# Earlier release of the attention accumulator banks in the vector engine's per-group attention epilogue (`attend`)

A Trainium2 kernel in raw Bass, reviewed for correctness before it was run.

## The reference

~~~python
import numpy as np
import jax
import jax.numpy as jnp
def _softmax(x, axis=-1):
    return jax.nn.softmax(x, axis=axis)
def _gelu(x):
    return jax.nn.gelu(x, approximate=True)
def _silu(x):
    return jax.nn.silu(x)
def _sigmoid(x):
    return jax.nn.sigmoid(x)
def _layernorm(x, axis=-1, eps=1e-05):
    m = jnp.mean(x, axis=axis, keepdims=True)
    v = jnp.var(x, axis=axis, keepdims=True)
    return (x - m) / jnp.sqrt(v + eps)
def _scatter_add(tgt, idx, src, axis=0):
    return tgt.at[idx].add(src)
def _segment_sum(src, seg, n):
    return jax.ops.segment_sum(src, seg, n)
kernel_name = 'mk_adj_preln_d4_adj_r2_574c8e'
def setup_inputs(seed: int=0):
    np.random.seed(seed)
    _w = jnp.asarray
    def _rec_inputs():
        import jax
        import jax.numpy as jnp
        _gk = jax.random.key(seed)
        x = -9.806e-05 + 1 * jax.random.normal(jax.random.fold_in(_gk, 1), (4096, 128), jnp.float32)
        _w = (1.0 + jnp.arange(4096, dtype=jnp.float32)) ** (-0.5)
        _w = _w / _w.mean()
        _pij = jnp.clip(0.00390625 * _w[:, None] * _w[None, :], 0.0, 1.0)
        _a = jax.random.uniform(jax.random.fold_in(_gk, 2), (4096, 4096)) < _pij
        _a = jnp.logical_or(_a, jnp.eye(4096, dtype=bool))
        _af = _a.astype(jnp.float32)
        adj = _af
        return (x, adj)
    x, adj = _rec_inputs()
    def _L0_gnn_setup():
        import jax, jax.numpy as jnp
        import numpy as np
        N, IN_DIM, OUT_DIM, HEADS = (2048, 128, 32, 4)
        EDGE_PROB = 0.015
        key = jax.random.key(seed)
        k1, k2, k3, k4 = jax.random.split(key, 4)
        x = jax.random.normal(k1, (N, IN_DIM), dtype=jnp.float32)
        adj = (jax.random.uniform(k2, (N, N)) < EDGE_PROB).astype(jnp.float32)
        adj = jnp.maximum(adj, jnp.eye(N, dtype=jnp.float32))
        W = jax.random.normal(k3, (IN_DIM, OUT_DIM * HEADS), dtype=jnp.float32) / np.sqrt(IN_DIM).astype(np.float32)
        a = jax.random.normal(k4, (2 * OUT_DIM,), dtype=jnp.float32) / np.sqrt(2 * OUT_DIM).astype(np.float32)
        return {'x': x, 'adj': adj, 'W': W, 'a': a}
    _L0_gnn_all = _L0_gnn_setup()
    _L0_gnn_in = {k: v for k, v in _L0_gnn_all.items() if k in ('W', 'a')}
    del _L0_gnn_all
    def _L1_gnn_setup():
        import jax, jax.numpy as jnp
        import numpy as np
        key = jax.random.key(seed)
        k1, k2, k3, k4 = jax.random.split(key, 4)
        n, in_dim, out_dim = (8192, 128, 128)
        h = jax.random.normal(k1, (n, in_dim), dtype=jnp.float32)
        adj = jax.random.uniform(k2, (n, n), dtype=jnp.float32)
        W_self = jax.random.normal(k3, (in_dim, out_dim), dtype=jnp.float32) * (1.0 / np.sqrt(in_dim))
        W_neigh = jax.random.normal(k4, (in_dim, out_dim), dtype=jnp.float32) * (1.0 / np.sqrt(in_dim))
        return {'h': h, 'adj': adj, 'W_self': W_self, 'W_neigh': W_neigh}
    _L1_gnn_all = _L1_gnn_setup()
    _L1_gnn_in = {k: v for k, v in _L1_gnn_all.items() if k in ('W_self', 'W_neigh')}
    del _L1_gnn_all
    def _L2_gnn_setup():
        import jax, jax.numpy as jnp
        import numpy as np
        N, DIM = (8192, 128)
        def _gru_cell(x, h, W_ih, W_hh, b_ih, b_hh):
            gi = x @ W_ih.T + b_ih
            gh = h @ W_hh.T + b_hh
            i_r, i_z, i_n = jnp.split(gi, 3, axis=-1)
            h_r, h_z, h_n = jnp.split(gh, 3, axis=-1)
            r = jax.nn.sigmoid(i_r + h_r)
            z = jax.nn.sigmoid(i_z + h_z)
            n = jnp.tanh(i_n + r * h_n)
            return (1.0 - z) * n + z * h
        key = jax.random.key(seed)
        ks = jax.random.split(key, 8)
        states = jax.random.normal(ks[0], (N, DIM), dtype=jnp.float32)
        adj = jax.random.uniform(ks[1], (N, N), dtype=jnp.float32)
        s = 1.0 / np.sqrt(DIM)
        W_msg = jax.random.uniform(ks[2], (DIM, DIM), minval=-s, maxval=s, dtype=jnp.float32)
        b_msg = jax.random.uniform(ks[3], (DIM,), minval=-s, maxval=s, dtype=jnp.float32)
        W_ih = jax.random.uniform(ks[4], (3 * DIM, DIM), minval=-s, maxval=s, dtype=jnp.float32)
        W_hh = jax.random.uniform(ks[5], (3 * DIM, DIM), minval=-s, maxval=s, dtype=jnp.float32)
        b_ih = jax.random.uniform(ks[6], (3 * DIM,), minval=-s, maxval=s, dtype=jnp.float32)
        b_hh = jax.random.uniform(ks[7], (3 * DIM,), minval=-s, maxval=s, dtype=jnp.float32)
        return {'states': states, 'adj': adj, 'W_msg': W_msg, 'b_msg': b_msg, 'W_ih': W_ih, 'W_hh': W_hh, 'b_ih': b_ih, 'b_hh': b_hh}
    _L2_gnn_all = _L2_gnn_setup()
    _L2_gnn_in = {k: v for k, v in _L2_gnn_all.items() if k in ('W_msg', 'b_msg', 'W_ih', 'W_hh', 'b_ih', 'b_hh')}
    del _L2_gnn_all
    def _L3_gnn_setup():
        import jax, jax.numpy as jnp
        import numpy as np
        EPS = 1e-07
        MAX_TANH = 1.0 - 1e-06
        def _norm(v):
            return jnp.maximum(jnp.linalg.norm(v, axis=-1, keepdims=True), EPS)
        def log_map_zero(y):
            n = _norm(y)
            return jnp.arctanh(jnp.clip(n, 0.0, MAX_TANH)) * y / n
        def exp_map_zero(v):
            n = _norm(v)
            return jnp.tanh(n) * v / n
        def h_add(x, y):
            xy = jnp.sum(x * y, axis=-1, keepdims=True)
            x2 = jnp.sum(x * x, axis=-1, keepdims=True)
            y2 = jnp.sum(y * y, axis=-1, keepdims=True)
            num = (1.0 + 2.0 * xy + y2) * x + (1.0 - x2) * y
            den = 1.0 + 2.0 * xy + x2 * y2
            return num / jnp.maximum(den, EPS)
        def h_mul(x, W):
            return exp_map_zero(log_map_zero(x) @ W)
        key = jax.random.key(seed)
        k1, k2, k3, k4 = jax.random.split(key, 4)
        N, F_IN, F_OUT = (4096, 128, 128)
        x = 0.05 * jax.random.normal(k1, (N, F_IN), dtype=jnp.float32)
        a = (jax.random.uniform(k2, (N, N)) < 0.01).astype(jnp.float32)
        adj = a / jnp.maximum(a.sum(axis=1, keepdims=True), 1.0)
        lim_e = np.sqrt(6.0 / (F_IN + F_IN)) * np.sqrt(2.0)
        lim_l = np.sqrt(6.0 / (2 * F_IN + F_OUT)) * np.sqrt(2.0)
        embed = jax.random.uniform(k3, (F_IN, F_IN), minval=-lim_e, maxval=lim_e, dtype=jnp.float32)
        layer = jax.random.uniform(k4, (2 * F_IN, F_OUT), minval=-lim_l, maxval=lim_l, dtype=jnp.float32)
        embed_bias = jnp.zeros((F_IN,), dtype=jnp.float32)
        layer_bias = jnp.zeros((F_OUT,), dtype=jnp.float32)
        return {'x': x, 'adj': adj, 'embed': embed, 'layer': layer, 'embed_bias': embed_bias, 'layer_bias': layer_bias}
    _L3_gnn_all = _L3_gnn_setup()
    _L3_gnn_in = {k: v for k, v in _L3_gnn_all.items() if k in ('embed', 'layer', 'embed_bias', 'layer_bias')}
    del _L3_gnn_all
    return {'x': x, 'adj': adj, 'L0_gnn_W': _L0_gnn_in['W'], 'L0_gnn_a': _L0_gnn_in['a'], 'L1_gnn_W_self': _L1_gnn_in['W_self'], 'L1_gnn_W_neigh': _L1_gnn_in['W_neigh'], 'L2_gnn_W_msg': _L2_gnn_in['W_msg'], 'L2_gnn_b_msg': _L2_gnn_in['b_msg'], 'L2_gnn_W_ih': _L2_gnn_in['W_ih'], 'L2_gnn_W_hh': _L2_gnn_in['W_hh'], 'L2_gnn_b_ih': _L2_gnn_in['b_ih'], 'L2_gnn_b_hh': _L2_gnn_in['b_hh'], 'L3_gnn_embed': _L3_gnn_in['embed'], 'L3_gnn_layer': _L3_gnn_in['layer'], 'L3_gnn_embed_bias': _L3_gnn_in['embed_bias'], 'L3_gnn_layer_bias': _L3_gnn_in['layer_bias']}
def reference(x, adj, L0_gnn_W, L0_gnn_a, L1_gnn_W_self, L1_gnn_W_neigh, L2_gnn_W_msg, L2_gnn_b_msg, L2_gnn_W_ih, L2_gnn_W_hh, L2_gnn_b_ih, L2_gnn_b_hh, L3_gnn_embed, L3_gnn_layer, L3_gnn_embed_bias, L3_gnn_layer_bias):
    import jax
    import jax.numpy as jnp
    def _L0_gnn_ref(x, adj, W, a):
        import jax, jax.numpy as jnp
        import numpy as np
        N, IN_DIM, OUT_DIM, HEADS = (2048, 128, 32, 4)
        EDGE_PROB = 0.015
        n = x.shape[0]
        xp = (x @ W).reshape(n, HEADS, OUT_DIM)
        a_j, a_i = (a[:OUT_DIM], a[OUT_DIM:])
        s_j = jnp.einsum('nhd,d->nh', xp, a_j)
        s_i = jnp.einsum('nhd,d->nh', xp, a_i)
        scale = jnp.float32(1.0 / np.sqrt(OUT_DIM))
        e = (s_i[:, None, :] + s_j[None, :, :]) * scale
        e = e + ((1.0 - adj) * jnp.float32(-1000000000.0))[:, :, None]
        att = jax.nn.softmax(e, axis=1)
        out = jnp.einsum('ijh,jhd->ihd', att, xp)
        return out.reshape(n, HEADS * OUT_DIM)
    def _L1_gnn_ref(h, adj, W_self, W_neigh):
        import jax, jax.numpy as jnp
        import numpy as np
        deg = jnp.clip(jnp.sum(adj, axis=1, keepdims=True), 1.0)
        h_neigh = adj @ h / deg
        return h @ W_self + h_neigh @ W_neigh
    def _L2_gnn_ref(states, adj, W_msg, b_msg, W_ih, W_hh, b_ih, b_hh):
        import jax, jax.numpy as jnp
        import numpy as np
        N, DIM = (8192, 128)
        def _gru_cell(x, h, W_ih, W_hh, b_ih, b_hh):
            gi = x @ W_ih.T + b_ih
            gh = h @ W_hh.T + b_hh
            i_r, i_z, i_n = jnp.split(gi, 3, axis=-1)
            h_r, h_z, h_n = jnp.split(gh, 3, axis=-1)
            r = jax.nn.sigmoid(i_r + h_r)
            z = jax.nn.sigmoid(i_z + h_z)
            n = jnp.tanh(i_n + r * h_n)
            return (1.0 - z) * n + z * h
        agg = adj @ states
        msg = jax.nn.relu(agg @ W_msg.T + b_msg)
        return _gru_cell(msg, states, W_ih, W_hh, b_ih, b_hh)
    def _L3_gnn_ref(x, adj, embed, layer, embed_bias, layer_bias):
        import jax, jax.numpy as jnp
        import numpy as np
        EPS = 1e-07
        MAX_TANH = 1.0 - 1e-06
        def _norm(v):
            return jnp.maximum(jnp.linalg.norm(v, axis=-1, keepdims=True), EPS)
        def log_map_zero(y):
            n = _norm(y)
            return jnp.arctanh(jnp.clip(n, 0.0, MAX_TANH)) * y / n
        def exp_map_zero(v):
            n = _norm(v)
            return jnp.tanh(n) * v / n
        def h_add(x, y):
            xy = jnp.sum(x * y, axis=-1, keepdims=True)
            x2 = jnp.sum(x * x, axis=-1, keepdims=True)
            y2 = jnp.sum(y * y, axis=-1, keepdims=True)
            num = (1.0 + 2.0 * xy + y2) * x + (1.0 - x2) * y
            den = 1.0 + 2.0 * xy + x2 * y2
            return num / jnp.maximum(den, EPS)
        def h_mul(x, W):
            return exp_map_zero(log_map_zero(x) @ W)
        h = h_mul(x, embed)
        h = h_add(h, embed_bias[None, :])
        neigh = exp_map_zero(adj @ log_map_zero(h))
        out = h_mul(jnp.concatenate((x, neigh), axis=1), layer)
        out = h_add(out, layer_bias[None, :])
        return out
    h = jnp.maximum(_layernorm(x, axis=-1), 0.0)
    x = x + _L0_gnn_ref(h, adj, L0_gnn_W, L0_gnn_a)
    h = jnp.maximum(_layernorm(x, axis=-1), 0.0)
    x = x + _L1_gnn_ref(h, adj, L1_gnn_W_self, L1_gnn_W_neigh)
    h = jnp.maximum(_layernorm(x, axis=-1), 0.0)
    x = x + _L2_gnn_ref(h, adj, L2_gnn_W_msg, L2_gnn_b_msg, L2_gnn_W_ih, L2_gnn_W_hh, L2_gnn_b_ih, L2_gnn_b_hh)
    h = jnp.maximum(_layernorm(x, axis=-1), 0.0)
    x = x + _L3_gnn_ref(h, adj, L3_gnn_embed, L3_gnn_layer, L3_gnn_embed_bias, L3_gnn_layer_bias)
    return x
_drawn_inputs = setup_inputs
def setup_inputs(seed=0):
    import zlib
    import numpy as np
    out = dict(_drawn_inputs(seed))
    spreads = {'L3_gnn_embed_bias': (0.0, 0.8), 'L3_gnn_layer_bias': (0.0, 0.8)}
    factors = {'L0_gnn_a': 3.8,
     'L2_gnn_b_msg': 8.0,
     'L2_gnn_b_ih': 6.973,
     'L2_gnn_b_hh': 8.0,
     'L3_gnn_embed': 8.0}
    for name, (base, spread) in spreads.items():
        noise = np.random.default_rng([zlib.crc32(name.encode()), seed]).standard_normal(out[name].shape)
        drawn = base * np.exp(spread * noise) if base else spread * noise
        out[name] = jnp.asarray(drawn.astype(out[name].dtype))
    for name, factor in factors.items():
        out[name] = (out[name] * factor).astype(out[name].dtype)
    return out
~~~

## The kernel before

This version passed the check below.

Parts that the change does not touch are left out, as marked.

~~~python
import concourse.bass as bass
from concourse import mybir
from contextlib import ExitStack
P = 128
N = 4096
D = 128
NT = N // P
TG = 4
NG = NT // TG
GW = TG * P
HEADS = 4
HD = D // HEADS
SPLIT = 1024.0
EPS_LN = 1e-5
EPS_BALL = 1e-7
MAX_TANH = 1.0 - 1e-6
SERIES_BELOW = 0.25
WIDE_SPREAD = 8.0
PIECE_T = NT // 2
PIECE = PIECE_T * P
NPIECE = 2 * NT
ONE_FP8 = float(0x38)
WORK = 3 * PIECE
AHEAD = 12
EARLY = 3
PIECES = ((0, 1), (1, 2), (2, 4), (4, 6), (6, 8))
BATCHES = ((0, 4), (4, 7), (7, 8))
FIRST_TILES = 4
HI = D + HEADS + 1
LO = D + HEADS
OPW = HI + LO
CHUNKS = N // GW
TURNS_START, TURNS_ROWS, TURNS_MASK, TURNS_LOGITS, TURNS_OUT, TURNS_OPERAND = 3, 11, 3, 3, 4, 7
TURNS_HEAD = 4 + TURNS_LOGITS * CHUNKS + 5 + TURNS_OUT * CHUNKS + 1
TURNS_TILE = TURNS_MASK * CHUNKS + HEADS * TURNS_HEAD
TURN_ROWS = TURNS_START
TURN_ATTEND = TURN_ROWS + TURNS_ROWS * NT
BANKS_3 = (0, 1, 6, 7)
UNITS = ((0, 1), (2, 3), (4, 5), (6,), (7,))
TURN_OPERAND = TURN_ATTEND + TURNS_TILE * NT
TURN_END = TURN_OPERAND + TURNS_OPERAND * NT
MASKED = 1e9
M_SELF, M_NEIGH, M_MSG, M_HR, M_HZ, M_HN, M_EMB, M_TOP, M_BOT = range(9)
NM = 9
M_IH = NM
N_RAW = (NM + 3) * D
R_EMB, R_LAY = 0, D
R_COL = 2 * D
N_ROWS = R_COL + 8
W_TOP = 4096.0
def build_graph_stack(nc, x_rows, adj_pieces, proj, consts0, matrices, vectors, p1_rows, out_rows):
    fp32, fp16, u8, u32 = mybir.dt.float32, mybir.dt.float16, mybir.dt.uint8, mybir.dt.uint32
    fp8 = mybir.dt.float8e4
    ALU = mybir.AluOpType
    ACT = mybir.ActivationFunctionType
    AX = mybir.AxisListType
    import math
    SCALE = 1.0 / math.sqrt(HD)
    with ExitStack() as ctx:
        def sb(name, shape, dt):
            return ctx.enter_context(nc.sbuf_tensor(name, shape, dt))
        def sem(name):
            return ctx.enter_context(nc.semaphore(name))
# ... lines 64 to 89 left out
        numden = rowbuf[:].rearrange("p (t c) -> p t c", c=HI)
        xn = rowbuf[:, 0:GW].rearrange("p (t d) -> p t d", d=D)
        at = [0]
        def take_words(n):
# ... lines 94 to 135 left out
        Z_ONLY, H_ONLY, BOTH = (0, 1), (1, 2), (0, 2)
# ... lines 137 to 156 left out
        logits = early[:, 0:N]
        outs = early[:, N:N + HD]
        hT_all = region_st[:, 0:N]
        gen = region_st[:, N:]
# ... lines 161 to 166 left out
        acc = ctx.enter_context(nc.psum_tensor("acc", [P, 8, GW], fp32))
# ... lines 168 to 170 left out
        S = {n: sem(n) for n in (
# ... lines 172 to 174 left out
            "sq0_ready", "var0_ready", "rs0_ready", "pwa_ready", "ext_ready", "gen_step", "extT_full", "diag_ready", "extall_ready", "spread_ready", "spreadall_ready", "shift_ready", "w_ready", "whi_ready", "wlo_ready", "y_ready", "hi0_ready", "op0_ready",
            "acc_full", "acc_read", "xnew_ready", "hi_ready", "hs_ready",
            "top_ready", "topall_ready", "w16_ready", "odd_ready", "odd_sum", "flag_ready", "turn", "gen_in",
            "pre_tr", "pre_hT", "agg_full", "aThi_ready", "aT_ready", "l1_self", "l1_neigh",
# ... lines 179 to 205 left out
                if not self.per:
                    self.base, self.k = self.base + 1, 0
            def settle(self):
                self.eng.wait_ge(self.s, self.base + self.g * self.per + self.k)
            def link(self, ins):
                self.step(ins)
                self.settle()
        @block.sync
        def _(sp):
            def fetch_x(i):
                t0, t1 = PIECES[i][0] * TG, PIECES[i][1] * TG
                sp.dma_start(x[:, t0:t1, :], x_rows[:, t0:t1, :]).then_inc(x_in[i], 16)
            fetch_x(0)
            sp.dma_start(ident[:], consts0).then_inc(S["c0_in"], 16)
            sp.dma_start(pw, proj).then_inc(S["proj_in"], 16)
            for i in range(1, len(PIECES)):
                fetch_x(i)
            sp.dma_start(raw.rearrange("p m d -> p (m d)"), matrices).then_inc(S["c1_in"], 16)
            sp.dma_start(vec, vectors).then_inc(S["c2_in"], 16)
            sp.wait_ge(S["flag_ready"], 1)
            general = sp.value_load(flag, min_val=0, max_val=1)
            with sp.If(general > 0):
                sp.wait_ge(S["c1_in"], 16)
                sp.wait_ge(S["c2_in"], 16)
                sp.dma_start(x[:], x_rows).then_inc(S["gen_in"], 16)
                sp.dma_start(gw, proj).then_inc(S["gen_in"], 16)
                sp.wait_ge(S["gen_in"], 32)
                sp.sem_inc(S["turn"], 1)
                sp.wait_ge(S["turn"], TURN_END)
                sp.dma_start(raw.rearrange("p m d -> p (m d)"), matrices).then_inc(S["gen_in"], 16)
                sp.dma_start(vec, vectors).then_inc(S["gen_in"], 16)
                sp.wait_ge(S["gen_in"], 64)
                sp.sem_inc(S["turn"], 1)
            sp.sem_inc(S["p1_out"], 16)
            with sp.Fori(0, NG) as g:
                sp.wait_ge(S["p1_ready"], g + 1)
                sp.dma_start(p1_rows[:, group_of(g), :], tiles(p1_sb)).then_inc(S["p1_out"], 16)
            sp.wait_ge(S["p1_out"], 16 * NG + 16)
            sp.wait_ge(S["agg_full"], 2 * NG)
            def fetch_p1(u):
                g0, n = UNITS[u][0], len(UNITS[u])
                if u >= 2:
                    sp.wait_ge(S["v3_ready"], (UNITS[u - 2][-1] + 1) * TG)
                for g in UNITS[u]:
                    last = sp.dma_start(tiles(p1_in[g % 4]), p1_rows[:, g * TG:(g + 1) * TG, :])
                    last.then_inc(p1_in3[u], 16)
            def store(t0, t1, count):
                sp.wait_ge(S["x4_ready"], count)
                sp.dma_start(out_rows[:, t0:t1, :], x[:, t0:t1, :]).then_inc(S["out_done"], 16)
            fetch_p1(0)
            fetch_p1(1)
            for u, groups in enumerate(UNITS):
                if u + 2 < len(UNITS):
                    fetch_p1(u + 2)
                for g in groups[:-1] if u == len(UNITS) - 1 else groups:
                    store(g * TG, (g + 1) * TG, g + 1)
            store((NG - 1) * TG, NT - 2, NG)
            store(NT - 2, NT, NG + 1)
            sp.wait_ge(S["out_done"], 16 * (NG + 1))
        @block.vector
        def _(dve):
            v = nc.vector
            me = Steps(dve, S["dve_step"])
            def copy(dst, src):
                return v.tensor_scalar(dst, src, 1.0, None, ALU.mult)
            def anchor():
                v.memset(small[:, 50:51], 0.0)
            def statistics(g):
                anchor()
                for t in range(TG):
                    me.step(v.bn_stats(st[:, t, :], x[:, tile_of(g, t), :].rearrange("p a d -> p (a d)")))
                me.settle()
                anchor()
                for t in range(TG):
                    me.step(v.bn_aggr(mv[:, t, :], st[:, t, :]))
                me.settle()
                me.step(copy(mean[:, group_of(g)].rearrange("p (t a) -> p t a", a=1), mv[:, :, 0:1]))
                v.tensor_scalar(rs[:, group_of(g)].rearrange("p (t a) -> p t a", a=1), mv[:, :, 1:2], EPS_LN,
                                1.0 / SPLIT ** 2, ALU.add, ALU.mult).then_inc(S["ve_ready"], 1)
            def normalised(g, dst, steps=True):
                for t in range(TG):
                    last = v.tensor_scalar(dst(t), x[:, tile_of(g, t), :].rearrange("p a d -> p (a d)"),
                                           mean[:, tile_of(g, t)],
                                           rs[:, tile_of(g, t)], ALU.subtract, ALU.mult)
                    if steps and t < TG - 1:
                        me.step(last)
                return last
            v.memset(mhalf, -0.5)
            v.memset(ones_col, 1.0)
            v.memset(log_split, math.log(SPLIT))
            v.memset(ones_row, 1.0)
            me.link(v.memset(phalf, 0.5))
            v.memset(small[:, 49:50], 0.0).then_inc(S["consts_set"], 1)
            def centred(g):
                sums = mean[:, g * TG:(g + 1) * TG]
                rows = x[:, g * TG:(g + 1) * TG, :]
                dve.wait_ge(x_in[[lo <= g < hi for lo, hi in PIECES].index(True)], 16)
                me.link(v.tensor_reduce(sums, rows, AX.X, ALU.add))
                if g >= EARLY:
                    dve.wait_ge(S["tr0_full"], g - EARLY + 1)
                    dve.wait_ge(S["sq0_ready"], g - EARLY + 1)
                sums_b = sums.rearrange("p (t a) -> p t a", a=1).to_broadcast([P, TG, D])
                v.scalar_tensor_tensor(xn_early[:, g % EARLY, :, :], sums_b, -1.0 / D, rows, ALU.mult,
                                       ALU.add).then_inc(S["xn0_ready"], 1)
            def projected(g):
                dve.wait_ge(S["xp_full"], g + 1)
                for half in range(2):
                    b = bank[2 + g % 2 * 2 + half][:, 0:2 * (D + HEADS)].rearrange("p (t c) -> p t c", c=D + HEADS)
                    t0 = g * TG + 2 * half
                    me.step(copy(w[:, t0:t0 + 2, :], b[:, :, D:D + HEADS]))
                    last = copy(xp[:, t0:t0 + 2, :], b[:, :, 0:D])
                    if half == 0:
                        me.step(last)
                last.then_inc(S["xp_read"], 1)
            def variances(i):
                dve.wait_ge(S["sq0_ready"], BATCHES[i][1])
                cols = rs[:, BATCHES[i][0] * TG:BATCHES[i][1] * TG]
                v.tensor_scalar(cols, cols, 1.0 / D, EPS_LN, ALU.mult, ALU.add).then_inc(S["var0_ready"], 1)
            for g in range(NG):
                centred(g)
                if g == 0:
                    dve.wait_ge(S["proj_in"], 16)
                    me.step(copy(pwa[:, 0:D], pw[:, 0:D]))
                    me.step(v.tensor_tensor_reduce(out=junk, in0=pw[:, D:2 * D], in1=pw[:, D:2 * D], scale=1.0, scalar=0.0,
                                                   op0=ALU.mult, op1=ALU.add, accum_out=ext[:, 8:9]))
                    dve.wait_ge(S["wa_full"], 1)
                    me.link(copy(pwa[:, D:D + HEADS], bank[7][:, 0:HEADS]))
                    v.memset(small[:, 50:51], 0.0).then_inc(S["pwa_ready"], 1)
                if g == 5:
                    variances(0)
                if g >= 2:
                    projected(g - 2)
            variances(1)
            projected(NG - 2)
            variances(2)
            projected(NG - 1)
            dve.wait_ge(S["xp_read"], NG)
            dve.wait_ge(S["rs0_ready"], len(BATCHES))
            rs_b = rs[:].rearrange("p (t a) -> p t a", a=1).to_broadcast([P, NT, HEADS])
            me.link(v.tensor_tensor(w[:], w[:], rs_b, ALU.mult))
            v.tensor_reduce(ext[:, 0:4], w[:].rearrange("p t h -> p h t"), AX.X, ALU.max).then_inc(S["ext_ready"], 1)
            me.link(v.tensor_reduce(ext[:, 4:8], w[:].rearrange("p t h -> p h t"), AX.X, ALU.min))
            v.tensor_scalar(ext[:, 4:8], ext[:, 4:8], -1.0, None, ALU.mult).then_inc(S["spread_ready"], 1)
            me.step(v.memset(op0[:, :, D + HEADS:HI], 1.0))
            dve.wait_ge(S["extT_full"], 1)
            me.link(v.tensor_reduce(rden[0:4, 0:1], bank[7][0:4, 0:P], AX.X, ALU.max))
            v.tensor_scalar(rden[0:4, 4:8], ident[0:4, 0:4], rden[0:4, 0:1], None, ALU.mult).then_inc(S["diag_ready"], 1)
            dve.wait_ge(S["extall_ready"], 1)
            me.step(copy(extall[:, 0:4], bank[7][:, P:P + 4]))
            top_b = bank[7][:, P:P + 4].rearrange("p (a h) -> p a h", a=1).to_broadcast([P, NT, HEADS])
            v.tensor_tensor(w[:], w[:], top_b, ALU.subtract).then_inc(S["shift_ready"], 1)
            dve.wait_ge(S["w_ready"], 1)
            me.link(v.tensor_tensor(w_rs, w[:], rs_b, ALU.mult))
            def weighted(g):
                y = xp[:, g * TG:(g + 1) * TG, :]
                yh = y.rearrange("p t (h d) -> p (t h) d", d=HD)
                wb = w_rs[:, g * TG:(g + 1) * TG, :].rearrange("p t h -> p (t h)")
                wb = wb.rearrange("p (c a) -> p c a", a=1).to_broadcast([P, TG * HEADS, HD])
                v.tensor_tensor(yh, yh, wb, ALU.mult).then_inc(S["y_ready"], 1)
            def operand_low(g):
                dve.wait_ge(S["y_ready"], g + 1)
                dve.wait_ge(S["hi0_ready"], g + 1)
                v.tensor_tensor(op0[:, g * TG:(g + 1) * TG, HI:HI + D], xp[:, g * TG:(g + 1) * TG, :],
                                op0[:, g * TG:(g + 1) * TG, 0:D], ALU.subtract).then_inc(S["op0_ready"], 1)
            weighted(0)
            dve.wait_ge(S["whi_ready"], 1)
            v.tensor_tensor(op0[:, :, HI + D:OPW], w[:], op0[:, :, D:D + HEADS], ALU.subtract).then_inc(S["wlo_ready"], 1)
            for g in range(NG):
                if g + 1 < NG:
                    weighted(g + 1)
                operand_low(g)
            dve.wait_ge(S["c0_in"], 16)
            me.step(copy(ident16[:], ident[:]))
            dve.wait_ge(S["c1_in"], 16)
            me.link(v.tensor_scalar(magnitude.bitcast(u32), raw[:, 0:NM, :].bitcast(u32), 0x7FFFFFFF, None, ALU.bitwise_and))
            v.tensor_reduce(top, magnitude, AX.X, ALU.max).then_inc(S["top_ready"], 1)
            def spread_is_wide():
                dve.wait_ge(S["spreadall_ready"], 1)
                me.link(v.tensor_tensor(rden[:, 0:4], extall[:, 0:4], extall[:, 4:8], ALU.add))
                me.link(v.tensor_reduce(wide, rden[:, 0:4], AX.X, ALU.max))
                me.link(v.tensor_scalar(wide, wide, WIDE_SPREAD / SCALE, None, ALU.is_gt))
                me.link(v.tensor_scalar(rden[:, 4:5], extall[:, 8:9], (60000.0 / SPLIT) ** 2 / D, None, ALU.is_gt))
                me.link(v.tensor_tensor(wide, wide, rden[:, 4:5], ALU.max))
            def attend(g, prev):
                last = isinstance(g, int) and g == NG - 1
                if prev is not None:
                    low_operand(prev, 0, xn, hs_a)
                dve.wait_ge(S["acc_full"], (g + 1) * TG)
                sums = acc[:, TG:2 * TG, :]
                me.step(v.tensor_scalar(deg[:, group_of(g)].rearrange("p (t a) -> p t a", a=1), sums[:, :, D + HEADS:HI],
                                        1.0, None, ALU.mult))
                rd = rden.rearrange("p (t h) -> p t h", h=HEADS)
                me.step(copy(rd, sums[:, :, HI + D:OPW]))
                me.link(copy(xn, sums[:, :, HI:HI + D]))
                me.step(v.tensor_tensor(rd, rd, sums[:, :, D:D + HEADS], ALU.add))
                me.link(v.tensor_tensor(xn, xn, sums[:, :, 0:D], ALU.add))
                me.link(v.tensor_scalar(rden, rden, 1e-12, None, ALU.max))
                me.link(v.reciprocal(rden, rden))
                num = xn.rearrange("p t (h d) -> p t h d", d=HD)
                rb = rden.rearrange("p (t h a) -> p t h a", h=HEADS, a=1).to_broadcast([P, TG, HEADS, HD])
                v.tensor_tensor(xn.rearrange("p t (h d) -> p t h d", d=HD), num, rb, ALU.mult).then_inc(S["acc_read"], 1)
                dve.wait_ge(S["acc_read"], g + 1)
                me.link(v.tensor_tensor(x[:, group_of(g), :], x[:, group_of(g), :], xn, ALU.add))
                statistics(g)
                if last:
                    dve.wait_ge(S["spreadall_ready"], 1)
                    me.link(v.tensor_reduce(odd, deg[:], AX.X, ALU.min))
                    me.link(v.tensor_scalar(odd, odd, 0.5, None, ALU.is_lt))
                    v.tensor_tensor(odd, odd, wide, ALU.max).then_inc(S["odd_ready"], 1)
                high_operand(g, 0, xn)
                if last:
                    low_operand(g, 0, xn, hs_a)
            def high_operand(g, count, xnew):
                dve.wait_ge(S["rs_ready"], g + count + 1)
                normalised(g, lambda t: xnew[:, t, :]).then_inc(S["xnew_ready"], 1)
            def low_operand(g, count, xnew, hs):
                dve.wait_ge(S["hi_ready"], g + count + 1)
                dve.wait_ge(S["xnew_ready"], g + count + 1)
                v.scalar_tensor_tensor(hs[:, group_of(g), 1, :], xnew, 0.0, hs[:, group_of(g), 0, :],
                                       ALU.max, ALU.subtract).then_inc(S["hs_ready"], 1)
                dve.wait_ge(S["hs_ready"], g + count + 1)
            def prepare_weights(me):
                dve.wait_ge(S["c2_in"], 16)
                dve.wait_ge(S["topall_ready"], 1)
                me.link(v.tensor_scalar(floor, topall, 1e-30, 1.0 / W_TOP, ALU.max, ALU.mult))
                me.link(v.reciprocal(w_scale, floor))
                for m in range(NM):
                    me.step(v.tensor_scalar(raw[:, m, :], raw[:, m, :], w_scale[:, m:m + 1], None, ALU.mult))
                me.settle()
                me.link(copy(w16[:, 0, :, :], raw[:, 0:NM, :]))
                me.step(v.tensor_tensor(w16[:, 1, :, :], raw[:, 0:NM, :], w16[:, 0, :, :], ALU.subtract))
                me.step(v.tensor_scalar(w_unsplit, floor, 1.0 / SPLIT, None, ALU.mult))
                me.step(copy(w_unscale, floor))
                me.step(v.tensor_scalar(ih_scale, w_scale[:, M_HR:M_HZ + 1], SPLIT, None, ALU.mult))
                me.link(v.tensor_scalar(b_hn, w_scale[:, M_HN:M_HN + 1], SPLIT, None, ALU.mult))
                me.step(v.tensor_tensor(b_hn, b_hn, b_hh[:, 2:3], ALU.mult))
                me.step(v.tensor_tensor(brz, b_ih[:, 0:2], b_hh[:, 0:2], ALU.add))
                for i in range(2):
                    me.step(v.tensor_scalar(tile(w_ih, i), raw[:, M_IH + i, :], ih_scale[:, i:i + 1], None, ALU.mult))
                me.step(copy(tile(w_ih, 2), raw[:, M_IH + 2, :]))
                for b, y2 in ((b3e, y2e), (b3l, y2l)):
                    me.link(v.tensor_tensor_reduce(out=dve_junk[:, 0:D], in0=b, in1=b, scale=1.0, scalar=0.0, op0=ALU.mult,
                                                   op1=ALU.add, accum_out=y2))
                v.memset(small[:, 51:52], 0.0).then_inc(S["w16_ready"], 1)
            attend(0, None)
            attend(1, 0)
            spread_is_wide()
            prepare_weights(me)
            with dve.Fori(2, NG - 1) as g:
                me.loop(g - 2, 8 + 2 * TG + 1 + TG - 1)
                attend(g, g - 1)
            me.end(NG - 3)
            attend(NG - 1, NG - 2)
            def general_attention():
                turn = S["turn"]
                def row_of(v3, i):
                    return v3[:, bass.ds(i, 1), :].rearrange("p a d -> p (a d)")
                def tile_statistics(i, at, scale):
                    dve.wait_ge(turn, at)
                    anchor()
                    v.bn_stats(gst, row_of(x, i)).then_inc(turn, 1)
                    dve.wait_ge(turn, at + 1)
                    anchor()
                    v.bn_aggr(gmv, gst).then_inc(turn, 1)
                    dve.wait_ge(turn, at + 2)
                    v.tensor_scalar(grs, gmv[:, 1:2], EPS_LN, scale, ALU.add, ALU.mult).then_inc(turn, 1)
                    dve.wait_ge(turn, at + 4)
                    v.tensor_scalar(gxn, row_of(x, i), gmv[:, 0:1], grs, ALU.subtract, ALU.mult).then_inc(turn, 1)
                dve.wait_ge(turn, 2)
                copy(wa, bank[0][:, 0:2 * HEADS]).then_inc(turn, 1)
                with dve.Fori(0, NT) as i:
                    at = i * TURNS_ROWS + TURN_ROWS
                    tile_statistics(i, at, 1.0)
                    dve.wait_ge(turn, at + 5)
                    v.tensor_scalar(gxn, gxn, 0.0, None, ALU.max).then_inc(turn, 1)
                    dve.wait_ge(turn, at + 7)
                    copy(tile(pT, 0), bank[0][:, 0:D]).then_inc(turn, 1)
                    dve.wait_ge(turn, at + 8)
                    copy(hT_all[:, bass.ds(i * D, D)], tile(pT, 0)).then_inc(turn, 1)
                    dve.wait_ge(turn, at + 10)
                    copy(row_of(xp, i), bank[1][:, 0:D]).then_inc(turn, 1)
                with dve.Fori(0, NT) as i:
                    at = i * TURNS_TILE + TURN_ATTEND
                    for c in range(CHUNKS):
                        k = at + c * TURNS_MASK
                        dve.wait_ge(turn, k)
                        src = adj[:, bass.ds(i, 1), c * TG:(c + 1) * TG, :].rearrange("p a j n -> p (a j n)")
                        v.tensor_scalar(a16, src, 1.0 / ONE_FP8, None, ALU.mult).then_inc(turn, 1)
                        dve.wait_ge(turn, k + 2)
                        v.tensor_scalar(missing[:, c * GW:(c + 1) * GW], bank[0], -1.0, 1.0, ALU.mult,
                                        ALU.add).then_inc(turn, 1)
                    for h in range(HEADS):
                        k = at + (CHUNKS * TURNS_MASK + h * TURNS_HEAD)
                        dve.wait_ge(turn, k)
                        copy(wa_wide, wa[:, h:h + 1].to_broadcast([P, D])).then_inc(turn, 1)
                        dve.wait_ge(turn, k + 1)
                        copy(tile(pT, 0), hT_all[:, bass.ds(i * D, D)]).then_inc(turn, 1)
                        dve.wait_ge(turn, k + 3)
                        copy(s_dst, bank[1][:, 0:1]).then_inc(turn, 1)
                        for c in range(CHUNKS):
                            kc = k + (4 + c * TURNS_LOGITS)
                            lc = logits[:, c * GW:(c + 1) * GW]
                            dve.wait_ge(turn, kc + 1)
                            v.tensor_scalar(lc, bank[2], s_dst, SCALE, ALU.add, ALU.mult).then_inc(turn, 1)
                            dve.wait_ge(turn, kc + 2)
                            v.scalar_tensor_tensor(lc, missing[:, c * GW:(c + 1) * GW], -MASKED, lc, ALU.mult,
                                                   ALU.add).then_inc(turn, 1)
                        k = k + (4 + CHUNKS * TURNS_LOGITS)
                        dve.wait_ge(turn, k)
                        v.tensor_reduce(gmax, logits, AX.X, ALU.max).then_inc(turn, 1)
                        dve.wait_ge(turn, k + 1)
                        v.tensor_scalar(gmax, gmax, -1.0, None, ALU.mult).then_inc(turn, 1)
                        dve.wait_ge(turn, k + 3)
                        v.reciprocal(gden, gden).then_inc(turn, 1)
                        dve.wait_ge(turn, k + 4)
                        v.memset(outs, 0.0).then_inc(turn, 1)
                        for c in range(CHUNKS):
                            kc = k + (5 + c * TURNS_OUT)
                            dve.wait_ge(turn, kc + 1)
                            copy(pT, bank[3]).then_inc(turn, 1)
                            dve.wait_ge(turn, kc + 3)
                            v.tensor_tensor(outs, outs, bank[4][:, 0:HD], ALU.add).then_inc(turn, 1)
                        dve.wait_ge(turn, k + (5 + CHUNKS * TURNS_OUT))
                        xh = x[:, bass.ds(i, 1), h * HD:(h + 1) * HD].rearrange("p a d -> p (a d)")
                        v.scalar_tensor_tensor(xh, outs, gden, xh, ALU.mult, ALU.add).then_inc(turn, 1)
                with dve.Fori(0, NT) as i:
                    at = i * TURNS_OPERAND + TURN_OPERAND
                    tile_statistics(i, at, 1.0 / SPLIT ** 2)
                    hi = hs_a[:, bass.ds(i, 1), 0, :].rearrange("p a d -> p (a d)")
                    lo = hs_a[:, bass.ds(i, 1), 1, :].rearrange("p a d -> p (a d)")
                    dve.wait_ge(turn, at + 5)
                    v.tensor_scalar(hi, gxn, 0.0, None, ALU.max).then_inc(turn, 1)
                    dve.wait_ge(turn, at + 6)
                    v.scalar_tensor_tensor(lo, gxn, 0.0, hi, ALU.max, ALU.subtract).then_inc(turn, 1)
                dve.wait_ge(turn, TURN_END + 1)
                prepare_weights(Steps(dve, S["gen_step"]))
            dve.wait_ge(S["odd_sum"], 1)
            v.tensor_scalar(flag, bank[3][0:1, 0:1], 0.5, None, ALU.is_gt).then_inc(S["flag_ready"], 1)
            me.link(v.tensor_scalar(deg[:], deg[:], 1.0, None, ALU.max))
            me.link(v.reciprocal(deg[:], deg[:]))
            dve.wait_ge(S["flag_ready"], 1)
            general = dve.value_load(flag, min_val=0, max_val=1)
            with dve.If(general > 0):
                general_attention()
            me.step(v.tensor_scalar(deg[:], deg[:], w_unscale[:, M_NEIGH:M_NEIGH + 1], None, ALU.mult))
            def low_aggregate(g, count):
                dve.wait_ge(S["aThi_ready"], g + count + 1)
                src = agg[:, bass.ds((g + count) % 2, 1), :].rearrange("p a n -> p (a n)") if count < 2 * NG else bank[BANKS_3[g % 4]]
                v.scalar_tensor_tensor(aT16[:, 1, :], src, 1.0 / SPLIT, aT16[:, 0, :], ALU.mult,
                                       ALU.subtract).then_inc(S["aT_ready"], 1)
            with dve.Fori(0, NG) as g:
                me.loop(g, TG + 1 + 2 * TG + 1 + (TG - 1))
                low_aggregate(g, 0)
                dve.wait_ge(S["l1_self"], g + 1)
                dve.wait_ge(S["l1_neigh"], g + 1)
                for t in range(TG):
                    xt = x[:, tile_of(g, t), :].rearrange("p a d -> p (a d)")
                    me.step(v.scalar_tensor_tensor(xt, tile(bank[3], t), deg[:, tile_of(g, t)], xt, ALU.mult, ALU.add))
                me.settle()
                me.link(v.scalar_tensor_tensor(x[:, group_of(g), :], tiles(bank[4]), w_unsplit[:, M_SELF:M_SELF + 1],
                                               x[:, group_of(g), :], ALU.mult, ALU.add))
                statistics(g)
                high_operand(g, NG, tiles(dT))
                low_operand(g, NG, tiles(dT), hs_b)
            me.end(NG)
            C = col4
            def artanh_start(part):
                nrm, (clipped, floored) = pair(NE_Z, part), (pair(CL, part), pair(NRM, part))
                me.step(v.tensor_scalar(floored, nrm, EPS_BALL, None, ALU.max))
                v.tensor_scalar(clipped, nrm, EPS_BALL, MAX_TANH, ALU.max, ALU.min).then_inc(S["ln_in"], 1)
            def artanh_series(part, count):
                clipped, square, series = pair(CL, part), pair(PP, part), pair(SER, part)
                dve.wait_ge(S["ln_in"], count)
                me.link(v.tensor_tensor(square, clipped, clipped, ALU.mult))
                me.step(v.reciprocal(pair(KAP, part), pair(NRM, part)))
                me.link(v.tensor_scalar(series, square, 1.0 / 11, None, ALU.mult))
                for k in (9, 7, 5, 3):
                    me.link(v.scalar_tensor_tensor(series, series, 1.0 / k, square, ALU.add, ALU.mult))
                me.step(v.scalar_tensor_tensor(series, series, 1.0, clipped, ALU.add, ALU.mult))
                me.step(v.tensor_scalar(pair(MASK, part), clipped, SERIES_BELOW, None, ALU.is_lt))
            def artanh_finish(part, count):
                series, at = pair(SER, part), pair(AT, part)
                dve.wait_ge(S["ln_out"], count)
                me.link(v.tensor_tensor(at, pair(LNP, part), pair(LNM, part), ALU.subtract))
                me.link(v.scalar_tensor_tensor(series, at, -0.5, series, ALU.mult, ALU.add))
                me.link(v.tensor_tensor(series, series, pair(MASK, part), ALU.mult))
                me.link(v.scalar_tensor_tensor(at, at, 0.5, series, ALU.mult, ALU.add))
                me.link(v.tensor_tensor(pair(KAP, part), at, pair(KAP, part), ALU.mult))
            def dots(e_tiles, bias, scale):
                for t in range(TG):
                    me.step(v.tensor_tensor_reduce(out=tile(dve_junk, t), in0=e_tiles(t), in1=bias, scale=scale,
                                                   scalar=0.0, op0=ALU.mult, op1=ALU.add, accum_out=C(DOT)[:, t:t + 1]))
            def exp_argument(kappa):
                me.link(v.tensor_tensor(C(N2), C(NE_E), kappa, ALU.mult))
                v.tensor_scalar(C(N2), C(N2), EPS_BALL, None, ALU.max).then_inc(S["th_in"], 1)
            def sum_coefficients(kappa, th_count, y2):
                dve.wait_ge(S["th_in"], th_count)
                me.link(v.reciprocal(C(ALF), C(N2)))
# ... lines 604 to 626 left out
            def layer2(a, b, c):
                A, B, E = a is not None, b is not None, c is not None
# ... lines 629 to 854 left out
        def _(act):
# ... lines 856 to 883 left out
            with act.Fori(0, NG) as g:
                high_part(g, 0, xn, hs_a, ACT.Relu)
            def own_rows_T(g, cnt):
                act.wait_ge(S["pre_tr"], g + cnt + 1)
                a.activation(hT16, tr16, ACT.Copy).then_inc(S["pre_hT"], 1)
            def high_aggregate(g, cnt, square):
# ... lines 890 to 893 left out
                a.activation(aT16[:, 0, :], src, ACT.Copy, scale=1.0 / SPLIT).then_inc(S["aThi_ready"], 1)
            def square_sums(src, sums, scale=1.0):
                for t in range(TG):
                    last = a.activation(tile(junk8, t), src(t), ACT.Square, scale=scale, accum_out=sums[:, t:t + 1])
                return last
            def logarithms(part, n):
# ... lines 900 to 919 left out
            def layer2(s, b, c):
                A, B, E = s is not None, b is not None, c is not None
# ... lines 922 to 1008 left out
        def _(pe):
# ... lines 1010 to 1162 left out
            FIRST, SECOND, THIRD, FOURTH = range(2 * NG, 2 * NG + 4)
# ... lines 1164 to 1206 left out
            for it in range(FIRST_TILES, NT):
                if it % TG == 0:
                    if it >= 2 * TG:
                        aggregate(0, 2 * it - 4 * TG, 2 * it - 2 * TG)
                    pe.wait_ge(S["acc_read"], it // TG)
                tile_is_in(it)
                attend(it, range(NT)).then_inc(S["acc_full"], 1)
# ... lines 1214 to 1220 left out
            with pe.If(general > 0):
# ... lines 1222 to 1232 left out
                with pe.Fori(0, NT) as i:
# ... lines 1234 to 1239 left out
                    for h in range(HEADS):
# ... lines 1241 to 1248 left out
                        for c in range(CHUNKS):
# ... lines 1250 to 1252 left out
                            for t in range(TG):
                                last = mm(bank[4][:, 0:HD], tile(pT, t), xp[:, c * TG + t, h * HD:(h + 1) * HD],
                                          start=(t == 0), stop=(t == TG - 1))
                            last.then_inc(turn, 1)
# ... lines 1257 to 1288 left out
def kernel(**inputs):
# ... lines 1290 to 1297 left out
    for h in range(HEADS):
        blocks[h * HD:(h + 1) * HD, h] = g["L0_gnn_a"][:HD]
        blocks[h * HD:(h + 1) * HD, HEADS + h] = g["L0_gnn_a"][HD:]
    arrays = {
        "x_rows": g["x"].reshape(NT, P, D).transpose(1, 0, 2),
# ... lines 1303 to 1314 left out
    args = [nc.dram_tensor(k, a.shape, _mybir.dt.from_np(a.dtype), kind="ExternalInput").ap() for k, a in arrays.items()]
    p1 = nc.dram_tensor("p1_rows", (P, NT, D), _mybir.dt.float32, kind="Internal").ap()
    out = nc.dram_tensor("out_rows", (P, NT, D), _mybir.dt.float32, kind="ExternalOutput").ap()
# ... lines 1318 to 1321 left out
~~~

## The change

The PE may refill PSUM banks 4–7 with the next group's attention sums once `acc_read` has risen. The change moves that increment from the final normalising multiply to the last instruction that reads PSUM, the add of the two `xn` halves. The clamp, the reciprocal and the multiply, which use only SBUF, can then overlap the PE's next group. The multiply becomes an ordinary linked step, so the number of counted steps per trip stays the same.

~~~diff
--- before.py
+++ after.py
@@ -397,15 +397,15 @@
                 rd = rden.rearrange("p (t h) -> p t h", h=HEADS)
                 me.step(copy(rd, sums[:, :, HI + D:OPW]))
                 me.link(copy(xn, sums[:, :, HI:HI + D]))
                 me.step(v.tensor_tensor(rd, rd, sums[:, :, D:D + HEADS], ALU.add))
-                me.link(v.tensor_tensor(xn, xn, sums[:, :, 0:D], ALU.add))
+                v.tensor_tensor(xn, xn, sums[:, :, 0:D], ALU.add).then_inc(S["acc_read"], 1)
                 me.link(v.tensor_scalar(rden, rden, 1e-12, None, ALU.max))
                 me.link(v.reciprocal(rden, rden))
                 num = xn.rearrange("p t (h d) -> p t h d", d=HD)
                 rb = rden.rearrange("p (t h a) -> p t h a", h=HEADS, a=1).to_broadcast([P, TG, HEADS, HD])
-                v.tensor_tensor(xn.rearrange("p t (h d) -> p t h d", d=HD), num, rb, ALU.mult).then_inc(S["acc_read"], 1)
                 dve.wait_ge(S["acc_read"], g + 1)
+                me.link(v.tensor_tensor(xn.rearrange("p t (h d) -> p t h d", d=HD), num, rb, ALU.mult))
                 me.link(v.tensor_tensor(x[:, group_of(g), :], x[:, group_of(g), :], xn, ALU.add))
                 statistics(g)
                 if last:
                     dve.wait_ge(S["spreadall_ready"], 1)
~~~

## The check

The check is the build for the chip, then a run in the instruction-level simulator with its race detector on. The run must end, and the outputs must be finite and agree with the reference within bounds. The ways it can end:

A. it passes
B. a data race: two accesses to the same memory (SBUF, PSUM or DRAM) that nothing orders, a PSUM bank conflict among them
C. a semaphore race: a wait that different increments can meet, or an increment or clear that is not ordered with a wait and can change what the wait sees
D. deadlock or hang: instructions wait on each other for ever, whether the build finds the cycle, the simulator stops, or the run times out
E. NaN or inf turns up in an output or on the way
F. wrong values: finite, but they differ from the reference by more than the check allows
G. a read of memory that was never written or still holds another tile's data, or an access out of bounds
H. the build refuses the kernel: no space, an operand or instruction that the hardware rules do not allow, or a check of the builder such as low-precision accumulation
I. the chip stops the program with an error

## The review, before the run

**Ordering on `rden` (highest risk).** `rd` is a view of `rden`. After the change the sequence on the vector engine is:

1. `me.step(copy(rd, ...))`, then `me.link(copy(xn, ...))`. The link settles both.
2. `me.step(v.tensor_tensor(rd, rd, sums[:, :, D:D + HEADS], ALU.add))`. This only increments `dve_step`.
3. `v.tensor_tensor(xn, xn, sums[:, :, 0:D], ALU.add).then_inc(S["acc_read"], 1)`. This has no wait after it.
4. `me.link(v.tensor_scalar(rden, rden, 1e-12, None, ALU.max))`. This reads and rewrites `rden`.

`link` is `step` followed by `settle`, so its wait comes after its own instruction. In the old code the `me.link` on the `xn` add at position 3 supplied the wait that also covered the `rd` add at position 2. With that link gone, nothing waits between the `rd` add and the clamp. The settle after position 4 comes too late. `dve.wait_ge(S["acc_read"], g + 1)` stands after the reciprocal, also too late for the clamp.

Within one trip the counts show it. `deg` is step 1, the `rd` copy is 2, the `xn` copy is 3 (wait for 3), and the `rd` add is 4. The clamp is 5 and issues when only 3 has been awaited.

**Does same-engine order excuse it?** The Trainium skill's "VectorE: DVE Perf Modes" page says the pipeline drain does not make a same-engine read-after-write safe and that a semaphore does. It also reports that one intervening op removed the stale read on silicon, and the `xn` add is such an op. A race detector needs an ordering edge, however, not distance.

The rest of the kernel is written as though distance does not count. `statistics` calls `me.settle()` between four `bn_stats` and four `bn_aggr`, although each pair is several instructions apart. The engine also waits on its own semaphores, as in `dve.wait_ge(S["hs_ready"], g + count + 1)`. No visible dependent pair in the old `attend` lacks a wait.

**PSUM release.** The `xn` add is the last reader of `sums`. The `deg`, `rd` copy and `xn` copy reads are settled. The `rd` add precedes the `xn` add in the same in-order queue, so `acc_read` covers it. The kernel already relies on that property for `mean`, which is published through `ve_ready`. The PE's `pe.wait_ge(S["acc_read"], it // TG)` still protects banks 4–7, so no bank conflict is expected.

**`xn`.** The `xn` add reads a settled copy. The multiply waits for `acc_read` at `g + 1`, which is the `xn` add, and the reciprocal before it is linked. The addition into `x` follows a linked multiply. Reuse of `xn` by the next group is guarded by `low_operand(prev, ...)`, which waits on `hi_ready` first. All safe.

**Counts.** `acc_read` still rises once per `attend`, so `NG` in all, from one engine. Counted steps lose the `xn` add and gain the multiply, so there are still 8 before `statistics`. The trip total stays at 8 + 8 + 1 + 3 = 20 with TG = 4, matching `me.loop(g - 2, 8 + 2 * TG + 1 + TG - 1)`. No hang and no ambiguous wait.

**Numerics, shapes, memory.** The same arithmetic runs on the same operands, dtypes and views. Nothing new is allocated and no unwritten bytes are read. If the simulator executes the engine in order, the values agree with the old version, so the fault would be reported as a race and not as a wrong result.

**Least trusted place:** the clamp of `rden`, which follows an unsettled `me.step` write of the same bytes, in every one of the eight groups.

Chances: A 9%, B 86%, C 1%, D 1%, E 0.5%, F 1.5%, G 0.5%, H 0.3%, I 0.2%.

Forecast: B

## The result

The version failed with a data race.

~~~text
RaceCondition: Single-core race (core 0)
READ(small) without proper synchronization with prior op WRITE(small) which is DVE instruction #96, but this READ is only synchronized with DVE instructions through #95.
Prior Instruction I-304 : DVE TensorTensor wait:S[dve_step]>=47 out=[dt.float32@small_set+32:[[252, 128], [1, 16]]] in=[dt.float32@small_set+32:[[252, 128], [1, 16]], dt.float32@acc_set+2176:[[4096, 128], [512, 4], [1, 4]]] op=AluOpType.add  update:S[dve_step]++1
Current Instruction I-306 : DVE TensorScalarPtr out=[dt.float32@small_set+32:[[252, 128], [1, 16]]] in=[dt.float32@small_set+32:[[252, 128], [1, 16]], 0.000000000001] op0=AluOpType.max reverse0=False op1=AluOpType.bypass reverse1=False apply_transpose=False is_tensor_scalar_addr=False is_scalar_tensor_tensor=False is_tensor_tensor_scan=False negate_second_output=False  update:S[dve_step]++1
~~~

## The repair

A later version passed the same check. Against the failing version:

~~~diff
--- before.py
+++ after.py
@@ -393,18 +393,19 @@
                 dve.wait_ge(S["acc_full"], (g + 1) * TG)
                 sums = acc[:, TG:2 * TG, :]
                 me.step(v.tensor_scalar(deg[:, group_of(g)].rearrange("p (t a) -> p t a", a=1), sums[:, :, D + HEADS:HI],
                                         1.0, None, ALU.mult))
                 rd = rden.rearrange("p (t h) -> p t h", h=HEADS)
                 me.step(copy(rd, sums[:, :, HI + D:OPW]))
                 me.link(copy(xn, sums[:, :, HI:HI + D]))
                 me.step(v.tensor_tensor(rd, rd, sums[:, :, D:D + HEADS], ALU.add))
                 v.tensor_tensor(xn, xn, sums[:, :, 0:D], ALU.add).then_inc(S["acc_read"], 1)
+                me.settle()
                 me.link(v.tensor_scalar(rden, rden, 1e-12, None, ALU.max))
                 me.link(v.reciprocal(rden, rden))
                 num = xn.rearrange("p t (h d) -> p t h d", d=HD)
                 rb = rden.rearrange("p (t h a) -> p t h a", h=HEADS, a=1).to_broadcast([P, TG, HEADS, HD])
                 dve.wait_ge(S["acc_read"], g + 1)
                 me.link(v.tensor_tensor(xn.rearrange("p t (h d) -> p t h d", d=HD), num, rb, ALU.mult))
                 me.link(v.tensor_tensor(x[:, group_of(g), :], x[:, group_of(g), :], xn, ALU.add))
                 statistics(g)
                 if last:
~~~

## Why

**The fault.** In `attend`, `rd` is a view of `rden`, so these two lines touch the same bytes:

- `me.step(v.tensor_tensor(rd, rd, sums[:, :, D:D + HEADS], ALU.add))` writes them.
- `me.link(v.tensor_scalar(rden, rden, 1e-12, None, ALU.max))` reads and rewrites them.

A `step` only counts the instruction. A `link` calls `self.step(ins)` and then `self.settle()`, so its wait comes after its own instruction.

In the passing version the line between them was `me.link(v.tensor_tensor(xn, xn, sums[:, :, 0:D], ALU.add))`. The settle inside that link waited for the `xn` add and, because the counter is cumulative, for the `rd` add too. The change turned it into a plain instruction with `.then_inc(S["acc_read"], 1)`. That removed the count of the `xn` add and also the only wait between the `rd` add and the clamp.

**The numbers in the message.** Prior instruction I-304 is a TensorTensor add whose second input starts at `acc_set+2176`. That is 4 × 512 + 128, the start of bank 4 plus D, which is `sums[:, :, D:D + HEADS]`. Its output, 16 floats at `small_set+32`, is `rden`. I-306 is the max with 0.000000000001 on the same 16 floats, which is the clamp.

I-304 waits for `S[dve_step]>=47`. The counted steps before the first `attend` are:

- 1 for the `phalf` memset;
- 8 in `centred`;
- 3 in the `g == 0` block;
- 24 in `projected`;
- 8 more up to and including the `magnitude` link.

The sum is 44. In `attend(0, None)` the `deg` step is 45, the `rd` copy 46 and the `xn` copy 47. The wait on I-304 is therefore the settle of the `xn` copy's link, in the first group. The `rd` add is step 48.

I-306 carries no wait, so the vector engine has still awaited only 47. That matches "only synchronized with DVE instructions through #95" while the write is #96. The later wait for `acc_read` at `g + 1` would have covered the `rd` add, but it stands after both the clamp and the reciprocal.

**The repair.** It is one line, `me.settle()`, placed after the `xn` add and before the clamp. At that point the counter includes the `rd` add, so in the first group the clamp waits for 48. This is a real semaphore wait between the write and the read, so it cures the missing order and does not merely quiet the detector.

A settle adds no increment. The loop's per-trip count `8 + 2 * TG + 1 + TG - 1` = 20 therefore still holds.

The early release of banks 4–7 stays in the repaired version, and that version passed. So the moved `acc_read` increment was not itself a conflict with the PE. The multiply, now linked after the `acc_read` wait, also stays unchanged.

**Not settled.** The run stopped at the race, so it does not show whether the failing version's outputs would have agreed with the reference. Moving `dve.wait_ge(S["acc_read"], g + 1)` ahead of the clamp should also give the order, because the `xn` add follows the `rd` add in the same queue; not run.

## On a chip

Harm on a chip is possible in principle but looks unlikely, and no run shows it. The Trainium skill's page "VectorE: DVE Perf Modes" reports stale reads between two consecutive, unsynchronised Vector instructions and says that one intervening op removed them; here the `xn` add stands between, which is an observation on other instruction pairs and not a guarantee.

## The review in hindsight

The forecast was right, and so was the cause. The deciding step was to ask what the removed link had covered besides its own instruction: "the `me.link` on the `xn` add at position 3 supplied the wait that also covered the `rd` add at position 2."

The count then closed it: "The clamp is 5 and issues when only 3 has been awaited." With the 44 steps before the first `attend` added, this is the tool's 47 awaited, with the clamp as step 49 and the `rd` add it depends on as step 48.

The review also kept apart what the chip might tolerate and what the detector requires. It knew that an intervening op had hidden the stale read on silicon and still forecast a race. Its judgement that the early release of the PSUM banks was safe, and that the trip count stayed at 20, agrees with the repaired version, which keeps both and passes. No real flaw stands out.

## What to carry to other kernels

When an instruction loses its wait or moves its increment to another semaphore, list every earlier counted instruction that the old wait also covered, and find the wait that now covers each before the next reader or writer of the same bytes. On a cumulative step counter one settle often serves several writes, so removing it can expose a pair that the edited line does not touch. A wait placed after the reader does not help, and an unrelated instruction in between did not satisfy the detector here: both versions that passed have an awaited semaphore between the write and the read, although the two are on the same engine.
